# A change to a kernel

A Trainium2 kernel in raw Bass. Each change is traced through the code before it is run; then its result is given, and at the end why.

## The inputs

From the reference program:

~~~python
kernel_name = 'mk_adaln_attn_ffn_d1_seqx_r8_6bf23b'
~~~

The reference program's inputs, by name, type and shape:

~~~text
x: float32 [2, 512, 128]
cond_8: float32 [2, 8]
L0_cond_W_up: float32 [8, 256, 128]
L0_cond_b_up: float32 [8, 256]
L0_cond_W_gate: float32 [8, 256, 128]
L0_cond_b_gate: float32 [8, 256]
L0_cond_W_down: float32 [8, 128, 256]
L0_cond_b_down: float32 [8, 128]
L0_attn_Wq: float32 [128, 128]
L0_attn_bq: float32 [128]
L0_attn_Wk: float32 [128, 128]
L0_attn_bk: float32 [128]
L0_attn_Wv: float32 [128, 128]
L0_attn_bv: float32 [128]
L0_attn_Wo: float32 [128, 128]
L0_attn_bo: float32 [128]
L0_attn_conv_w: float32 [16, 16, 3]
L0_attn_conv_b: float32 [16]
L0_cond2_W_base: float32 [128, 128]
L0_cond2_b_base: float32 [128]
L0_cond2_As: float32 [8, 16, 128]
L0_cond2_Bs: float32 [8, 128, 16]
L0_ffn_wg: float32 [128, 8]
L0_ffn_w1: float32 [8, 128, 512]
L0_ffn_b1: float32 [8, 512]
L0_ffn_w2: float32 [8, 512, 128]
L0_ffn_b2: float32 [8, 128]
~~~

## The kernel

This version passes the check below. Parts that the changes do not touch are left out, as marked.

~~~python
import numpy as np
import concourse.bass as bass
from concourse import mybir
from contextlib import ExitStack
B, S, C = 2, 512, 128
H, DH, TAPS = 16, 8, 3
E, HE, HID = 8, 256, 512
T = B * S
NT = T // 128
QT = S // 128
G = 4
NG = H // G
U = G * QT
RING = 8
AHEAD = 4
TURN = 3
STAGES = 14
CAP = T // E
VW = 32
NJ = HID // 128
BQ, BK, BO, BB, CW = 0, 1, 2, 3, 4
CB = CW + H * TAPS
B1 = CB + H
WG = B1 + E * NJ
LW = WG + E
BV = LW + B
NCOLS = BV + C
WU, WGT, WD, EB = 0, HE, 2 * HE, 2 * HE + 2 * C
EW = EB + 5
ID, TRI, IO8, IP, IOTA = 0, 128, 256, 264, 272
NCONST = IOTA + E * CAP
def build(nc, cond, wexp, xT, wqkvo, lora, cols, b2row, w1, w2, consts, out):
    f32, f32r = mybir.dt.float32, mybir.dt.float32r
    u32 = mybir.dt.uint32
    ALU, ACT, AX = mybir.AluOpType, mybir.ActivationFunctionType, mybir.AxisListType
    with ExitStack() as ctx:
        def sb(name, shape, dt=f32):
            return ctx.enter_context(nc.sbuf_tensor(name, shape, dt))
        def sem(name):
            return ctx.enter_context(nc.semaphore(name))
        banks = [ctx.enter_context(nc.psum_tensor(n, [128, 512], f32))
                 for n in ("sc0", "sc1", "sc2", "sc3", "tp0", "tp1", "pvbank", "misc")]
        SC, TP, PV, MISC = banks[0:4], banks[4:6], banks[6], banks[7]
# ... lines 44 to 48 left out
        xTs = sb("xTs", [128, T])
# ... lines 50 to 52 left out
        weff = sb("weff", [128, B, 128])
        col = sb("col", [128, NCOLS])
# ... lines 55 to 57 left out
        cst = sb("cst", [128, NCONST])
        ones = sb("ones", [128, 128])
        ident, tri = cst[:, ID:ID + 128], cst[:, TRI:TRI + 128]
        RAW = sb("RAW", [128, NG, S])
        yT, q32 = RAW[:, 0:B, :], RAW[:, B, :]
        Qh = sb("Qh", [128, B, S], f32r)
        Ql = sb("Ql", [128, B, S], f32r)
        Kp = sb("Kp", [128, B, S + 2])
        V = sb("V", [128, B, QT, H, DH])
# ... lines 67 to 75 left out
        nbias = sb("nbias", [128, RING])
        Pb = sb("Pb", [128, RING, S])
        PT = sb("PT", [128, G, QT, S])
        rec = sb("rec", [128, NG, QT, G])
        O = sb("O", [128, QT, C])
        OT = sb("OT", [128, S])
        x1T = sb("x1T", [128, S])
        X1 = sb("X1", [128, NT, C])
        zT = sb("zT", [128, S])
        Zh = sb("Zh", [128, NT, C], f32r)
        Zl = sb("Zl", [128, NT, C], f32r)
        lg = sb("lg", [128, QT, E])
# ... lines 88 to 94 left out
        SR = sb("SR", [128, T])
        D = sb("D", [128, NT, T], f32r)
# ... lines 97 to 102 left out
        DT = flat[:, 0:1024]
        HT = [flat[:, 1024 + 512 * i:1536 + 512 * i].rearrange("p (j s) -> p j s", j=NJ) for i in range(2)]
        CT = flat[:, 2048:3072]
        OUT = flat[:, 3072:4096].rearrange("p (t m) -> p t m", t=NT)
# ... lines 107 to 115 left out
        def _(sp):
            sp.dma_start(condS[:, :], cond).then_inc(s["cond"], 16)
            sp.dma_start(xTs[:, :], xT).then_inc(s["xt"], 16)
            sp.wait_ge(s["cidx"], B)
            for b in range(B):
# ... lines 121 to 131 left out
        def _(pool):
            pool.memset(ones[:, :], 1.0).then_inc(s["ones"], 1)
            for b in range(B):
                pool.memset(Kp[:, b, 0:1], 0.0).then_inc(s["kpad"], 1)
                pool.memset(Kp[:, b, S + 1:S + 2], 0.0).then_inc(s["kpad"], 1)
            pool.memset(Vst[:, :, :, DH:DH + 1], 1.0).then_inc(s["vpad"], 1)
            pool.memset(Vst[:, :, :, DH + 1:VW], 0.0).then_inc(s["vpad"], 1)
            pool.wait_ge(s["cols"], 16)
            def fetch_taps(hd, o, n):
                src = col[:, CW + TAPS * o:CW + TAPS * (o + 1)] if isinstance(o, int) else \
                    col[:, bass.ds(CW + TAPS * o, TAPS)]
                pool.wait_ge(s["d"], hd)
                pool.tensor_copy(cwS[:, n, :], src).then_inc(s["cw"], 1)
            def low_half(hd, n):
                pool.wait_ge(s["cw"], hd + 3)
                pool.wait_ge(s["hi"], hd + 1)
                pool.tensor_tensor(Kl[:, n, :], kc[:, :], Kh[:, n, :].bitcast(f32), ALU.subtract)\
                    .then_inc(s["lo"], 1)
            def outer_taps(hd, b, n):
                pool.tensor_scalar(ta[:, :], Kp[:, b, 0:S], cwS[:, n, 0:1], 1.0, ALU.mult, ALU.mult)\
                    .then_inc(s["ac"], 1)
                pool.tensor_scalar(tc_[:, :], Kp[:, b, 2:S + 2], cwS[:, n, 2:3], 1.0, ALU.mult, ALU.mult)\
                    .then_inc(s["ac"], 1)
                pool.wait_ge(s["ac"], 2 * hd + 2)
                if not isinstance(hd, int) or hd >= 2:
                    pool.wait_ge(s["kc"], hd - 1)
                pool.tensor_tensor(td[:, n, :], ta[:, :], tc_[:, :], ALU.add).then_inc(s["d"], 1)
# ... lines 159 to 188 left out
        def _(act):
            act.dma_start(col[:, :], cols).then_inc(s["cols"], 16)
            act.dma_start(wq[:, :, :], wqkvo).then_inc(s["wq"], 16)
            act.dma_start(lo_w[:, :, :], lora).then_inc(s["lora"], 16)
            act.dma_start(cst[:, :], consts).then_inc(s["cst"], 16)
            def high_first(hd):
                act.wait_ge(s["kc"], hd + 1)
                act.activation(Kh[:, hd, :], kc[:, :], ACT.Copy).then_inc(s["hi"], 1)
# ... lines 197 to 199 left out
            for b in range(B):
# ... lines 201 to 212 left out
                act.wait_ge(s["qev"], b + 1)
                act.activation(Qh[:, b, :], q32[:, :], ACT.Copy).then_inc(s["qhi"], 1)
            high_first(1)
            def high_half(hd, n):
                act.wait_ge(s["kc"], hd + 1)
                act.wait_ge(s["sc"], QT * (hd - 1))
                act.activation(Kh[:, n, :], kc[:, :], ACT.Copy).then_inc(s["hi"], 1)
            def exp(n, k):
                act.wait_ge(s["mx"], n + 2)
                act.activation(Pb[:, k, :], Pb[:, k, :], ACT.Exp, bias=nbias[:, k:k + 1], scale=-1.0)\
                    .then_inc(s["ex"], 1)
            def stage_values(b, g):
                act.wait_ge(s["pv"], H * b + G * g + 1)
                src = V[:, b, :, bass.ds(G * g, G), :] if not isinstance(g, int) else \
                    V[:, b, :, G * g:G * g + G, :]
                act.activation(Vst[:, :, :, 0:DH], src, ACT.Copy).then_inc(s["vst"], 1)
            def after(b, k):
                tiles = slice(QT * b, QT * (b + 1))
                by_token = MISC[:, :].rearrange("p (t m) -> p t m", t=QT)
                if k == 4:
                    act.wait_ge(s["o2t"], b + 1)
                    act.activation(OT[:, :], MISC[:, :], ACT.Copy).then_inc(s["ote"], 1)
                elif k == 6:
                    act.wait_ge(s["xtr"], b + 1)
                    act.activation(X1[:, tiles, :], by_token, ACT.Copy).then_inc(s["xte"], 1)
                elif k == 8:
                    act.wait_ge(s["ztr"], b + 1)
                    act.activation(Zh[:, tiles, :], by_token, ACT.Copy).then_inc(s["zhi"], 1)
                elif k == 9:
                    act.wait_ge(s["nl"], b + 1)
                    act.activation(es[:, :, :], lg[:, :, :], ACT.Exp).then_inc(s["nla"], 1)
                elif k == 11:
                    act.wait_ge(s["srm"], b + 1)
                    act.activation(SR[:, S * b:S * (b + 1)], MISC[:, :], ACT.Copy).then_inc(s["sre"], 1)
            def unit(b, g, u):
                n = U * (NG * b + g) + u
                hd = H * b + G * g + u // QT
                if u % QT == 0 and (not isinstance(g, int) or hd + 2 < B * H):
                    high_half(hd + 2, (u // QT) % 2)
                if not isinstance(g, int) or n + AHEAD < U * NG * B:
                    exp(n + AHEAD, (u + AHEAD) % RING)
                if b == 1 and isinstance(g, int) and g == 0 and u >= 4:
                    after(0, u - 4)
                if u % 2 == 1:
                    act.wait_ge(s["tp"], n + 2)
                    act.activation(PT[:, u // QT % G, :, (u % QT) * 128:(u % QT + 1) * 128],
                                   TP[1][:, :].rearrange("p (k q) -> p k q", k=QT), ACT.Copy)\
                        .then_inc(s["eva"], 1)
                if u == 3:
                    stage_values(b, g)
            act.wait_ge(s["vev"], B)
            act.wait_ge(s["vpad"], 2)
            for k in range(AHEAD):
                exp(k, k)
            for u in range(TURN):
                unit(0, 0, u)
            with act.Fori(0, NG - 1) as g:
                for u in range(TURN, U + TURN):
                    unit(0, g, u)
            for u in range(TURN, U):
                unit(0, NG - 1, u)
            for u in range(U + TURN):
                unit(1, 0, u)
            with act.Fori(1, NG - 1) as g:
                for u in range(TURN, U + TURN):
                    unit(1, g, u)
            for u in range(TURN, U):
                unit(1, NG - 1, u)
            for k in range(STAGES):
# ... lines 282 to 284 left out
            for e in range(E):
                if e % 2 == 0:
# ... lines 287 to 289 left out
                    for j in range(NJ):
                        act.activation(HT[0][:, j, :], SC[2][:, j * 128:(j + 1) * 128], ACT.Relu,
                                       bias=col[:, B1 + NJ * e + j:B1 + NJ * e + j + 1]).then_inc(s["heva"], 1)
                act.wait_ge(s["eom"], e + 1)
                act.activation(EOh[:, e, :], TP[e % 2][:, 0:C], ACT.Copy).then_inc(s["eoh"], 1)
            act.wait_ge(s["cmb"], 1)
            act.activation(CT[:, 0:512], PV[:, :], ACT.Copy).then_inc(s["ctea"], 1)
        @block.vector
        def _(dve):
            dve.memset(nbias[:, 0:1], 0.0).then_inc(s["evd"], 1)
            dve.memset(nbias[:, 1:2], 0.0).then_inc(s["raw"], 1)
            dve.memset(nbias[:, 2:3], 0.0).then_inc(s["mx"], 1)
            dve.memset(spare[:, 0:2], 0.0).then_inc(s["spare"], 1)
            dve.wait_ge(s["cond"], 16)
            for b in range(B):
                dve.max(cmax[:, 8 * b:8 * b + 8], condS[:, E * b:E * b + E]).then_inc(s["cmax"], 1)
# ... lines 306 to 311 left out
            for b in range(B):
                dve.tensor_scalar(bs[:, b, :], lo_w[:, 1, :], col[:, LW + b:LW + b + 1], 2.0,
                                  ALU.mult, ALU.mult).then_inc(s["bsc"], 1)
            for b in range(B):
                dve.wait_ge(s[f"we{b}"], 16)
                dve.tensor_scalar(hb[:, b, :], we[:, b, EB:EB + 2], 0.5, None, ALU.mult).then_inc(s["hb"], 1)
            for b in range(B):
                dve.wait_ge(s["wefmm"], b + 1)
                dve.tensor_tensor(weff[:, b, :], MISC[:, 0:C], lo_w[:, 2, :], ALU.add).then_inc(s["wefe"], 1)
            def middle_tap(hd, b, o, n):
                at = CW + TAPS * o + 1
                w = col[:, at:at + 1] if isinstance(o, int) else col[:, bass.ds(at, 1)]
                dve.wait_ge(s["d"], hd + 1)
                dve.wait_ge(s["lo"], hd)
                dve.scalar_tensor_tensor(kc[:, :], Kp[:, b, 1:S + 1], w, td[:, n, :], ALU.mult, ALU.add)\
                    .then_inc(s["kc"], 1)
            for b in range(B):
# ... lines 329 to 334 left out
                for i in range(2):
                    dve.wait_ge(s["sm"], 2 * b + i + 1)
                    dve.wait_ge(s["mlp"], 4 * b + 3 + i)
                    dve.scalar_tensor_tensor(Hb[b][i], SC[2 + i][:, :], we[:, b, EB + 2 + i:EB + 3 + i],
                                             Sb_[b][i], ALU.add, ALU.mult).then_inc(s["hm"], 1)
                dve.wait_ge(s["ymm"], b + 1)
                dve.tensor_scalar(yT[:, b, :], TP[0][:, :], we[:, b, EB + 4:EB + 5], None, ALU.add)\
# ... lines 342 to 346 left out
                dve.tensor_scalar(q32[:, :], TP[1][:, :], col[:, BQ:BQ + 1], -float(DH) ** -0.5,
                                  ALU.add, ALU.mult).then_inc(s["qev"], 1)
                dve.wait_ge(s["vmm"], b + 1)
                bv = col[:, BV:BV + C].rearrange("p (h d) -> p h d", d=DH)
# ... lines 351 to 357 left out
            def maximum(n, k, o):
                cb = col[:, CB + o:CB + o + 1] if isinstance(o, int) else col[:, bass.ds(CB + o, 1)]
                dve.wait_ge(s["sc"], n + 1)
                dve.tensor_scalar(Pb[:, k, :], SC[k % 4][:, :], cb, None, ALU.subtract, ALU.min,
                                  accum_out=nbias[:, k:k + 1]).then_inc(s["mx"], 1)
            def raw_out(b, g):
                dve.wait_ge(s["pv"], H * b + G * g + G + 1)
                dst = RAW[:, g:g + 1, :] if isinstance(g, int) else RAW[:, bass.ds(g, 1), :]
                dve.tensor_copy(dst, PV[:, :].rearrange("p (a q) -> p a q", a=1)).then_inc(s["raw"], 1)
            def over_experts(a):
                return a.rearrange("p (t a) -> p t a", a=1).broadcast_to([128, QT, E])
            io8 = cst[:, IO8:IO8 + E].rearrange("p (a e) -> p a e", a=1).broadcast_to([128, QT, E])
            lmax, ssum, rs, gmax, idx, pos, keep, s1 = (r1[:, i, :] for i in range(8))
            def after(b, k):
                tiles = slice(QT * b, QT * (b + 1))
                n = [14 * b + (9 if k == 10 else 0)]
                def step(ins):
                    n[0] += 1
                    ins.then_inc(s["nr"], 1)
                    dve.wait_ge(s["nr"], n[0])
                if k < 4:
                    dve.wait_ge(s["otr"], NG * b + k + 1)
                    t = MISC[:, :].rearrange("p (j t w) -> p t j w", j=G, t=QT)
                    dve.reciprocal(rec[:, k, :, :], t[:, :, :, DH]).then_inc(s["rcp"], 1)
                    dve.wait_ge(s["rcp"], NG * b + k + 1)
                    r = rec[:, k, :, :].rearrange("p t (j a) -> p t j a", a=1)
                    dve.tensor_tensor(O[:, :, k * G * DH:(k + 1) * G * DH].rearrange("p t (j d) -> p t j d", d=DH),
                                      t[:, :, :, 0:DH], r.broadcast_to([128, QT, G, DH]), ALU.mult)\
                        .then_inc(s["on"], 1)
                elif k == 5:
                    dve.wait_ge(s["wo"], b + 1)
                    dve.scalar_tensor_tensor(x1T[:, :], MISC[:, :], col[:, BO:BO + 1], xTs[:, S * b:S * (b + 1)],
                                             ALU.add, ALU.add).then_inc(s["x1"], 1)
                elif k == 7:
                    dve.wait_ge(s["zmm"], b + 1)
                    dve.tensor_scalar(zT[:, :], MISC[:, :], col[:, BB:BB + 1], None, ALU.add).then_inc(s["zte"], 1)
                elif k == 8:
                    dve.wait_ge(s["zhi"], b + 1)
                    dve.tensor_tensor(Zl[:, tiles, :], MISC[:, :].rearrange("p (t m) -> p t m", t=QT),
                                      Zh[:, tiles, :].bitcast(f32), ALU.subtract).then_inc(s["zlo"], 1)
                elif k == 9:
                    L = MISC[:, 0:QT * E].rearrange("p (t e) -> p t e", e=E)
                    dve.wait_ge(s["lgm"], b + 1)
                    step(dve.tensor_reduce(lmax, L, AX.X, ALU.max))
                    dve.tensor_tensor(lg[:, :, :], L, over_experts(lmax), ALU.subtract).then_inc(s["nl"], 1)
                    dve.wait_ge(s["nla"], b + 1)
                    step(dve.tensor_reduce(ssum, es[:, :, :], AX.X, ALU.add))
# ... lines 405 to 409 left out
                    step(dve.tensor_reduce(idx, eq[:, :, :], AX.X, ALU.min))
                    step(dve.tensor_scalar(s1, idx, float(E), None, ALU.add))
                    dve.tensor_tensor(mask[:, tiles, :], io8, over_experts(s1), ALU.is_equal).then_inc(s["msk"], 1)
                elif k == 10:
                    dve.wait_ge(s["cum"], b + 1)
                    cum = MISC[:, 64:64 + QT * E].rearrange("p (t e) -> p t e", e=E)
                    step(dve.tensor_tensor(eq[:, :, :], cum, mask[:, tiles, :], ALU.mult))
                    step(dve.tensor_reduce(pos, eq[:, :, :], AX.X, ALU.add))
                    step(dve.tensor_scalar(keep, pos, float(CAP), None, ALU.is_le))
                    dve.tensor_tensor(gval[:, tiles], gmax, keep, ALU.mult).then_inc(s["rt"], 1)
                    step(dve.scalar_tensor_tensor(s1, idx, float(CAP), pos, ALU.mult, ALU.add))
                    step(dve.tensor_tensor(s1, s1, keep, ALU.mult))
                    dve.tensor_scalar(slot[:, tiles], s1, -1.0, None, ALU.add).then_inc(s["slt"], 1)
                    dve.wait_ge(s["slt"], b + 1)
                    for q in range(QT):
                        dve.tensor_scalar(diag[:, q, :], ident, slot[:, QT * b + q:QT * b + q + 1], None, ALU.mult)\
                            .then_inc(s["dg"], 1)
                elif k >= 11:
                    for t in {11: (0, 1), 12: (2,), 13: (3,)}.get(k, ()):
                        t += QT * b
                        dve.tensor_scalar(D[:, t, :], cst[:, IOTA:IOTA + T], slot[:, t:t + 1], None, ALU.is_equal)\
                            .then_inc(s["disp0"], 1)
            def unit(b, g, u):
                n = U * (NG * b + g) + u
                m, j = u + AHEAD, u // QT
                if not isinstance(g, int) or n + AHEAD < U * NG * B:
                    over = isinstance(g, int) and G * g + m // QT >= H
                    maximum(n + AHEAD, m % RING, G * g + m // QT - (H if over else 0))
                if b == 1 and isinstance(g, int) and g == 0 and u >= 4:
                    after(0, u - 4)
                if u % 2 == 0:
                    dve.wait_ge(s["tp"], n + 2)
                    dve.tensor_copy(PT[:, j % G, :, (u % QT) * 128:(u % QT + 1) * 128],
                                    TP[0][:, :].rearrange("p (k q) -> p k q", k=QT))\
                        .then_inc(s["evd"], 1)
                if u % QT == 2 and (not isinstance(g, int) or H * b + G * g + j + 3 < B * H):
                    over = isinstance(g, int) and G * g + j + 3 >= H
                    middle_tap(H * b + G * g + j + 3, b + 1 if over else b,
                               G * g + j + 3 - (H if over else 0), (j + 1) % 2)
                if u == U + 2:
                    if isinstance(g, int) and b:
                        dve.wait_ge(s["otr"], NG * b)
                    raw_out(b, g)
                elif u == 2 and b == 1:
                    raw_out(0, NG - 1)
            middle_tap(1, 0, 1, 1)
            for k in range(AHEAD):
                maximum(k, k, 0)
            middle_tap(2, 0, 2, 0)
            for u in range(TURN):
                unit(0, 0, u)
            with dve.Fori(0, NG - 1) as g:
                for u in range(TURN, U + TURN):
                    unit(0, g, u)
            for u in range(TURN, U):
                unit(0, NG - 1, u)
            dve.wait_ge(s["cst"], 16)
            for u in range(U + TURN):
                unit(1, 0, u)
            with dve.Fori(1, NG - 1) as g:
                for u in range(TURN, U + TURN):
                    unit(1, g, u)
            for u in range(TURN, U):
                unit(1, NG - 1, u)
            raw_out(1, NG - 1)
            for k in range(STAGES):
                after(1, k)
            dve.wait_ge(s["dsp"], 2)
            dve.tensor_copy(DT[:, 512:1024], SC[1][:, :]).then_inc(s["dted"], 1)
            dve.wait_ge(s["sre"], B)
            def spread(e):
                dve.tensor_scalar(D[:, e, :], SR[:, :], cst[:, IP + e:IP + e + 1], None, ALU.is_equal)\
                    .then_inc(s["dt2"], 1)
# ... lines 483 to 495 left out
            dve.wait_ge(s["cmb"], 2)
            dve.tensor_copy(CT[:, 512:1024], MISC[:, :]).then_inc(s["cted"], 1)
            for t in range(NT):
                dve.wait_ge(s["ftr"], t // QT + 1)
                bank = SC[t // QT]
                dve.scalar_tensor_tensor(OUT[:, t, :], bank[:, (t % QT) * 128:(t % QT + 1) * 128],
                                         gval[:, t:t + 1], X1[:, t, :], ALU.mult, ALU.add).then_inc(s["fo"], 1)
        @block.tensor
        def _(pe):
            pe.wait_ge(s["lora"], 16)
            for b in range(B):
                pe.wait_ge(s["bsc"], b + 1)
                if b:
                    pe.wait_ge(s["wefe"], b)
                pe.matmul(MISC[:, 0:C], lo_w[:, 0, :], bs[:, b, :], start=True, stop=True).then_inc(s["wefmm"], 1)
            pe.wait_ge(s["xt"], 16)
            pe.wait_ge(s["wq"], 16)
            for b in range(B):
# ... lines 514 to 525 left out
                for i in range(2):
                    pe.wait_ge(s["hm"], 2 * b + i + 1)
                    mm = pe.matmul(TP[0][:, :], we[:, b, WD + i * C:WD + (i + 1) * C], Hb[b][i],
                                   start=(i == 0), stop=(i == 1))
                mm.then_inc(s["ymm"], 1)
                pe.wait_ge(s["yev"], b + 1)
                if b:
                    pe.wait_ge(s["kev"], b)
                pe.matmul(PV[:, :], wq[:, 1, :], yT[:, b, :], start=True, stop=True).then_inc(s["kmm"], 1)
                if b:
                    pe.wait_ge(s["qev"], b)
                pe.matmul(TP[1][:, :], wq[:, 0, :], yT[:, b, :], start=True, stop=True).then_inc(s["qmm"], 1)
                if b == 0:
                    pe.wait_ge(s["wefe"], B)
                else:
                    pe.wait_ge(s["vev"], b)
                for k in range(QT):
                    mm = pe.matmul(MISC[:, k * 128:(k + 1) * 128], yT[:, b, k * 128:(k + 1) * 128], wq[:, 2, :],
                                   start=True, stop=True)
                mm.then_inc(s["vmm"], 1)
            def scores(n, hd, b, u):
                k, q = u % 4, u % QT
                qh, ql = Qh[:, b, q * 128:(q + 1) * 128], Ql[:, b, q * 128:(q + 1) * 128]
                h2 = (u // QT) % 2
                if q == 0:
                    pe.wait_ge(s["hi"], hd + 1)
                    pe.wait_ge(s["lo"], hd + 1)
                pe.wait_ge(s["mx"], n - 2)
                pe.matmul(SC[k][:, :], ql, Kh[:, h2, :], start=True, stop=False)
                pe.matmul(SC[k][:, :], qh, Kl[:, h2, :], start=False, stop=False)
                pe.matmul(SC[k][:, :], qh, Kh[:, h2, :], start=False, stop=True).then_inc(s["sc"], 1)
            def outputs(hd, j, gi):
                pe.wait_ge(s["evd"], 2 * hd + 3)
                pe.wait_ge(s["eva"], 2 * hd + 3)
                if j == 0:
                    pe.wait_ge(s["vst"], gi + 1)
                    pe.wait_ge(s["raw"], gi + 1)
                for k in range(QT):
                    for t in range(QT):
                        mm = pe.matmul(PV[32 * t:32 * t + VW, 128 * j:128 * (j + 1)], Vst[:, k, j, :],
                                       PT[:, j, k, 128 * t:128 * (t + 1)], start=(k == 0), stop=(k == QT - 1))
                mm.then_inc(s["pv"], 1)
            def after(b, k):
                def turn(src, name):
                    for q in range(QT):
                        mm = pe.transpose(MISC[:, q * 128:(q + 1) * 128], src(q), ident)
                    mm.then_inc(s[name], 1)
                if k < 4:
                    if k:
                        pe.wait_ge(s["on"], NG * b + k)
                    elif b:
                        pe.wait_ge(s["sre"], b)
                    pe.wait_ge(s["raw"], NG * (b + 1) + 1)
                    turn(lambda j: RAW[:, k, j * 128:(j + 1) * 128], "otr")
                elif k == 4:
                    pe.wait_ge(s["on"], NG * (b + 1))
                    turn(lambda q: O[:, q, :], "o2t")
                elif k == 5:
                    pe.wait_ge(s["ote"], b + 1)
                    pe.matmul(MISC[:, :], wq[:, 3, :], OT[:, :], start=True, stop=True).then_inc(s["wo"], 1)
                elif k == 6:
                    pe.wait_ge(s["x1"], b + 1)
                    turn(lambda q: x1T[:, q * 128:(q + 1) * 128], "xtr")
                elif k == 7:
                    pe.wait_ge(s["xte"], b + 1)
                    pe.matmul(MISC[:, :], weff[:, b, :], x1T[:, :], start=True, stop=True).then_inc(s["zmm"], 1)
                elif k == 8:
                    pe.wait_ge(s["zte"], b + 1)
                    turn(lambda q: zT[:, q * 128:(q + 1) * 128], "ztr")
                elif k == 9:
                    pe.wait_ge(s["zlo"], b + 1)
                    for q in range(QT):
                        mm = pe.matmul(MISC[:, q * E:(q + 1) * E], zT[:, q * 128:(q + 1) * 128],
                                       col[:, WG:WG + E], start=True, stop=True)
                    mm.then_inc(s["lgm"], 1)
                elif k == 10:
                    pe.wait_ge(s["msk"], b + 1)
                    for q in range(QT):
                        t = QT * b + q
                        for p in range(t + 1):
                            mm = pe.matmul(MISC[:, 64 + q * E:64 + (q + 1) * E], ones[:, :] if p < t else tri,
                                           mask[:, p, :], start=(p == 0), stop=(p == t))
                    mm.then_inc(s["cum"], 1)
                elif k == 11:
                    pe.wait_ge(s["dg"], QT * (b + 1))
                    pe.matmul(MISC[:, :], ones[:, :], diag, start=True, stop=True).then_inc(s["srm"], 1)
            def unit(b, g, u):
                gi = NG * b + g
                n, m = U * gi + u, u + AHEAD
                if not isinstance(g, int) or n + AHEAD < U * NG * B:
                    over = isinstance(g, int) and G * g + m // QT >= H
                    scores(n + AHEAD, H * b + G * g + m // QT, b + 1 if over else b, m)
                pe.wait_ge(s["ex"], n + 2)
                pe.wait_ge(s["evd" if u % 2 == 0 else "eva"], (U // 2) * gi + u // 2 + 1)
                for k in range(QT):
                    mm = pe.transpose(TP[u % 2][:, k * 128:(k + 1) * 128],
                                      Pb[:, u % RING, k * 128:(k + 1) * 128], ident)
                mm.then_inc(s["tp"], 1)
                if u % QT == 1 and not (isinstance(g, int) and b + g == 0 and u == 1):
                    outputs(H * b + G * g + u // QT - 1, (u // QT - 1) % G, gi - (1 if u == 1 else 0))
                if b == 1 and isinstance(g, int) and g == 0 and u >= 3:
                    after(0, u - 3)
            pe.wait_ge(s["cst"], 16)
            pe.wait_ge(s["ones"], 1)
            pe.wait_ge(s["hm"], 2 * B)
            pe.transpose(TP[0][:, 0:128], ones[:, :], ident).then_inc(s["tp"], 1)
            pe.transpose(TP[0][:, 128:256], ones[:, :], ident).then_inc(s["pv"], 1)
            for k in range(AHEAD):
                if k == 0:
                    pe.wait_ge(s["qhi"], B)
                    pe.wait_ge(s["qlo"], B)
# ... lines 637 to 641 left out
                pe.matmul(SC[k][:, :], qh, Kl[:, 0, :], start=False, stop=False)
                pe.matmul(SC[k][:, :], qh, Kh[:, 0, :], start=False, stop=True).then_inc(s["sc"], 1)
            for u in range(TURN):
                unit(0, 0, u)
            with pe.Fori(0, NG - 1) as g:
                for u in range(TURN, U + TURN):
                    unit(0, g, u)
            for u in range(TURN, U):
                unit(0, NG - 1, u)
            for u in range(U + TURN):
                unit(1, 0, u)
            with pe.Fori(1, NG - 1) as g:
                for u in range(TURN, U + TURN):
                    unit(1, g, u)
            for u in range(TURN, U):
                unit(1, NG - 1, u)
            outputs(B * H - 1, G - 1, B * NG - 1)
            for k in range(STAGES):
                after(1, k)
            for h in range(2):
                for t in range(NT):
# ... lines 663 to 666 left out
                    mm = pe.matmul(SC[h][:, :], Zh[:, t, :], D[:, t, 512 * h:512 * (h + 1)],
                                   start=False, stop=(t == NT - 1))
                mm.then_inc(s["dsp"], 1)
            def up(e):
                pe.wait_ge(s["dtea"], 1)
                pe.wait_ge(s["dted"], 1)
                if e >= 2:
                    pe.wait_ge(s[("heva", "hevd")[e % 2]], NJ * (e // 2))
                for j in range(NJ):
                    mm = pe.matmul(SC[2 + e % 2][:, j * 128:(j + 1) * 128], w1s[:, e, j * 128:(j + 1) * 128],
                                   DT[:, e * CAP:(e + 1) * CAP], start=True, stop=True)
                mm.then_inc(s["hmm"], 1)
            def down(e):
                pe.wait_ge(s[("heva", "hevd")[e % 2]], NJ * (e // 2 + 1))
                if e >= 2:
                    pe.wait_ge(s["eol"], e - 1)
                bank = TP[e % 2][:, 0:C]
                pe.matmul(bank, ones[0:1, :], b2s[0:1, e * C:(e + 1) * C], start=True, stop=False)
                for j in range(NJ):
                    mm = pe.matmul(bank, HT[e % 2][:, j, :], w2s[:, e, j, :], start=False, stop=(j == NJ - 1))
                mm.then_inc(s["eom"], 1)
            def combine(e):
                pe.wait_ge(s["eol"], e + 1)
                pe.wait_ge(s["dt2"], e + 1)
                for h, bank in enumerate((PV, MISC)):
                    pe.matmul(bank[:, :], EOl[:, e, :], D[:, e, 512 * h:512 * (h + 1)], start=(e == 0), stop=False)
                    mm = pe.matmul(bank[:, :], EOh[:, e, :], D[:, e, 512 * h:512 * (h + 1)],
                                   start=False, stop=(e == E - 1))
                    if e == E - 1:
                        mm.then_inc(s["cmb"], 1)
            pe.wait_ge(s["w1"], 16)
            pe.wait_ge(s["w2"], 16)
            pe.wait_ge(s["b2"], 16)
            pe.wait_ge(s["sre"], B)
            up(0)
            for e in range(E):
# ... lines 703 to 714 left out
def kernel(**a):
# ... lines 716 to 753 left out
    args = [nc.dram_tensor(k, v.shape, mybir.dt.from_np(v.dtype), kind="ExternalInput").ap()
            for k, v in arrays.items()]
    out = nc.dram_tensor("out", (T, C), mybir.dt.float32, kind="ExternalOutput").ap()
# ... lines 757 to 760 left out
~~~

## The check

Each version is built for the chip and then run in the instruction-level simulator with its race detector on. The run must end, and the outputs must be finite and agree with the reference within bounds. A version can fail by a data race, a semaphore race, a deadlock, NaN or inf, wrong values, a read of memory that it has not written, or a refusal by the build. The simulator fills memory that was never written with NaN and refuses most reads of bytes that still belong to an earlier tile.

## Change 1, to the kernel above

~~~diff
--- before.py
+++ after.py
@@ -13,8 +13,11 @@
 U = G * QT
 RING = 8
 AHEAD = 4
-TURN = 3
-STAGES = 14
+TURN = 5
+STAGES = 10
+AT_PE = {(0, 5): 0, (0, 7): 1, (0, 9): 2, (0, 11): 3, (0, 13): 4, (0, 16): 5, (NG - 1, 5): 6, (NG - 1, 8): 7}
+AT_ACT = {(0, 6): 0, (0, 10): 2, (0, 14): 4, (0, 17): 5, (NG - 1, 10): 7}
+AT_DVE = {(0, 8): 1, (0, 12): 3, (0, 15): 4, (0, 17): 5, (NG - 1, 6): 6, (NG - 1, 8): 8, (NG - 1, 11): 9}
 CAP = T // E
 VW = 32
 NJ = HID // 128
@@ -58,8 +61,9 @@
         cst = sb("cst", [128, NCONST])
         ones = sb("ones", [128, 128])
         ident, tri = cst[:, ID:ID + 128], cst[:, TRI:TRI + 128]
-        RAW = sb("RAW", [128, NG, S])
-        yT, q32 = RAW[:, 0:B, :], RAW[:, B, :]
+        RAW = sb("RAW", [128, S])
+        q32 = RAW
+        yT = sb("yT", [128, B, S])
         Qh = sb("Qh", [128, B, S], f32r)
         Ql = sb("Ql", [128, B, S], f32r)
         Kp = sb("Kp", [128, B, S + 2])
@@ -76,12 +80,11 @@
         nbias = sb("nbias", [128, RING])
         Pb = sb("Pb", [128, RING, S])
         PT = sb("PT", [128, G, QT, S])
-        rec = sb("rec", [128, NG, QT, G])
+        rec = sb("rec", [128, QT, G])
         O = sb("O", [128, QT, C])
         OT = sb("OT", [128, S])
-        x1T = sb("x1T", [128, S])
+        x1T, zT = yT[:, 0, :], yT[:, 1, :]
         X1 = sb("X1", [128, NT, C])
-        zT = sb("zT", [128, S])
         Zh = sb("Zh", [128, NT, C], f32r)
         Zl = sb("Zl", [128, NT, C], f32r)
         lg = sb("lg", [128, QT, E])
@@ -229,37 +232,37 @@
             def after(b, k):
                 tiles = slice(QT * b, QT * (b + 1))
                 by_token = MISC[:, :].rearrange("p (t m) -> p t m", t=QT)
-                if k == 4:
+                if k == 0:
                     act.wait_ge(s["o2t"], b + 1)
                     act.activation(OT[:, :], MISC[:, :], ACT.Copy).then_inc(s["ote"], 1)
-                elif k == 6:
+                elif k == 2:
                     act.wait_ge(s["xtr"], b + 1)
                     act.activation(X1[:, tiles, :], by_token, ACT.Copy).then_inc(s["xte"], 1)
-                elif k == 8:
+                elif k == 4:
                     act.wait_ge(s["ztr"], b + 1)
                     act.activation(Zh[:, tiles, :], by_token, ACT.Copy).then_inc(s["zhi"], 1)
-                elif k == 9:
+                elif k == 5:
                     act.wait_ge(s["nl"], b + 1)
                     act.activation(es[:, :, :], lg[:, :, :], ACT.Exp).then_inc(s["nla"], 1)
-                elif k == 11:
+                elif k == 7:
                     act.wait_ge(s["srm"], b + 1)
                     act.activation(SR[:, S * b:S * (b + 1)], MISC[:, :], ACT.Copy).then_inc(s["sre"], 1)
             def unit(b, g, u):
                 n = U * (NG * b + g) + u
                 hd = H * b + G * g + u // QT
-                if u % QT == 0 and (not isinstance(g, int) or hd + 2 < B * H):
-                    high_half(hd + 2, (u // QT) % 2)
-                if not isinstance(g, int) or n + AHEAD < U * NG * B:
-                    exp(n + AHEAD, (u + AHEAD) % RING)
-                if b == 1 and isinstance(g, int) and g == 0 and u >= 4:
-                    after(0, u - 4)
                 if u % 2 == 1:
                     act.wait_ge(s["tp"], n + 2)
                     act.activation(PT[:, u // QT % G, :, (u % QT) * 128:(u % QT + 1) * 128],
                                    TP[1][:, :].rearrange("p (k q) -> p k q", k=QT), ACT.Copy)\
                         .then_inc(s["eva"], 1)
+                if not isinstance(g, int) or n + AHEAD < U * NG * B:
+                    exp(n + AHEAD, (u + AHEAD) % RING)
+                if u % QT == 0 and (not isinstance(g, int) or hd + 2 < B * H):
+                    high_half(hd + 2, (u // QT) % 2)
                 if u == 3:
                     stage_values(b, g)
+                if b == 1 and isinstance(g, int):
+                    after(0, AT_ACT.get((g, u)))
             act.wait_ge(s["vev"], B)
             act.wait_ge(s["vpad"], 2)
             for k in range(AHEAD):
@@ -268,14 +271,14 @@
                 unit(0, 0, u)
             with act.Fori(0, NG - 1) as g:
                 for u in range(TURN, U + TURN):
-                    unit(0, g, u)
+                    unit(0, g + u // U, u % U)
             for u in range(TURN, U):
                 unit(0, NG - 1, u)
             for u in range(U + TURN):
-                unit(1, 0, u)
+                unit(1, u // U, u % U)
             with act.Fori(1, NG - 1) as g:
                 for u in range(TURN, U + TURN):
-                    unit(1, g, u)
+                    unit(1, g + u // U, u % U)
             for u in range(TURN, U):
                 unit(1, NG - 1, u)
             for k in range(STAGES):
@@ -299,6 +302,7 @@
             dve.memset(nbias[:, 0:1], 0.0).then_inc(s["evd"], 1)
             dve.memset(nbias[:, 1:2], 0.0).then_inc(s["raw"], 1)
             dve.memset(nbias[:, 2:3], 0.0).then_inc(s["mx"], 1)
+            dve.memset(nbias[:, 3:4], 0.0).then_inc(s["on"], 1)
             dve.memset(spare[:, 0:2], 0.0).then_inc(s["spare"], 1)
             dve.wait_ge(s["cond"], 16)
             for b in range(B):
@@ -361,41 +365,46 @@
                 dve.tensor_scalar(Pb[:, k, :], SC[k % 4][:, :], cb, None, ALU.subtract, ALU.min,
                                   accum_out=nbias[:, k:k + 1]).then_inc(s["mx"], 1)
             def raw_out(b, g):
-                dve.wait_ge(s["pv"], H * b + G * g + G + 1)
-                dst = RAW[:, g:g + 1, :] if isinstance(g, int) else RAW[:, bass.ds(g, 1), :]
-                dve.tensor_copy(dst, PV[:, :].rearrange("p (a q) -> p a q", a=1)).then_inc(s["raw"], 1)
+                dve.wait_ge(s["pv"], H * b + G * g + 1)
+                dve.wait_ge(s["otr"], NG * b + g)
+                dve.tensor_copy(RAW[:, :], PV[:, :]).then_inc(s["raw"], 1)
+            def normalise(b, g):
+                dve.wait_ge(s["otr"], NG * b + g + 1)
+                t = MISC[:, :].rearrange("p (j t w) -> p t j w", j=G, t=QT)
+                dve.reciprocal(rec[:, :, :], t[:, :, :, DH]).then_inc(s["rcp"], 1)
+                dve.wait_ge(s["rcp"], NG * b + g)
+                r = rec[:, :, :].rearrange("p t (j a) -> p t j a", a=1)
+                if isinstance(g, int):
+                    at = (g - 1) % NG * G * DH
+                    dst = O[:, :, at:at + G * DH]
+                else:
+                    dst = O[:, :, bass.ds(G * DH * (g - 1), G * DH)]
+                dve.tensor_tensor(dst.rearrange("p t (j d) -> p t j d", d=DH),
+                                  t[:, :, :, 0:DH], r.broadcast_to([128, QT, G, DH]), ALU.mult)\
+                    .then_inc(s["on"], 1)
             def over_experts(a):
                 return a.rearrange("p (t a) -> p t a", a=1).broadcast_to([128, QT, E])
             io8 = cst[:, IO8:IO8 + E].rearrange("p (a e) -> p a e", a=1).broadcast_to([128, QT, E])
             lmax, ssum, rs, gmax, idx, pos, keep, s1 = (r1[:, i, :] for i in range(8))
             def after(b, k):
                 tiles = slice(QT * b, QT * (b + 1))
-                n = [14 * b + (9 if k == 10 else 0)]
+                n = [14 * b + (9 if k == 6 else 0)]
                 def step(ins):
                     n[0] += 1
                     ins.then_inc(s["nr"], 1)
                     dve.wait_ge(s["nr"], n[0])
-                if k < 4:
-                    dve.wait_ge(s["otr"], NG * b + k + 1)
-                    t = MISC[:, :].rearrange("p (j t w) -> p t j w", j=G, t=QT)
-                    dve.reciprocal(rec[:, k, :, :], t[:, :, :, DH]).then_inc(s["rcp"], 1)
-                    dve.wait_ge(s["rcp"], NG * b + k + 1)
-                    r = rec[:, k, :, :].rearrange("p t (j a) -> p t j a", a=1)
-                    dve.tensor_tensor(O[:, :, k * G * DH:(k + 1) * G * DH].rearrange("p t (j d) -> p t j d", d=DH),
-                                      t[:, :, :, 0:DH], r.broadcast_to([128, QT, G, DH]), ALU.mult)\
-                        .then_inc(s["on"], 1)
-                elif k == 5:
+                if k == 1:
                     dve.wait_ge(s["wo"], b + 1)
-                    dve.scalar_tensor_tensor(x1T[:, :], MISC[:, :], col[:, BO:BO + 1], xTs[:, S * b:S * (b + 1)],
+                    dve.scalar_tensor_tensor(x1T, MISC[:, :], col[:, BO:BO + 1], xTs[:, S * b:S * (b + 1)],
                                              ALU.add, ALU.add).then_inc(s["x1"], 1)
-                elif k == 7:
+                elif k == 3:
                     dve.wait_ge(s["zmm"], b + 1)
-                    dve.tensor_scalar(zT[:, :], MISC[:, :], col[:, BB:BB + 1], None, ALU.add).then_inc(s["zte"], 1)
-                elif k == 8:
+                    dve.tensor_scalar(zT, MISC[:, :], col[:, BB:BB + 1], None, ALU.add).then_inc(s["zte"], 1)
+                elif k == 4:
                     dve.wait_ge(s["zhi"], b + 1)
                     dve.tensor_tensor(Zl[:, tiles, :], MISC[:, :].rearrange("p (t m) -> p t m", t=QT),
                                       Zh[:, tiles, :].bitcast(f32), ALU.subtract).then_inc(s["zlo"], 1)
-                elif k == 9:
+                elif k == 5:
                     L = MISC[:, 0:QT * E].rearrange("p (t e) -> p t e", e=E)
                     dve.wait_ge(s["lgm"], b + 1)
                     step(dve.tensor_reduce(lmax, L, AX.X, ALU.max))
@@ -410,7 +419,7 @@
                     step(dve.tensor_reduce(idx, eq[:, :, :], AX.X, ALU.min))
                     step(dve.tensor_scalar(s1, idx, float(E), None, ALU.add))
                     dve.tensor_tensor(mask[:, tiles, :], io8, over_experts(s1), ALU.is_equal).then_inc(s["msk"], 1)
-                elif k == 10:
+                elif k == 6:
                     dve.wait_ge(s["cum"], b + 1)
                     cum = MISC[:, 64:64 + QT * E].rearrange("p (t e) -> p t e", e=E)
                     step(dve.tensor_tensor(eq[:, :, :], cum, mask[:, tiles, :], ALU.mult))
@@ -424,9 +433,8 @@
                     for q in range(QT):
                         dve.tensor_scalar(diag[:, q, :], ident, slot[:, QT * b + q:QT * b + q + 1], None, ALU.mult)\
                             .then_inc(s["dg"], 1)
-                elif k >= 11:
-                    for t in {11: (0, 1), 12: (2,), 13: (3,)}.get(k, ()):
-                        t += QT * b
+                elif k in (8, 9):
+                    for t in range(QT * b + 2 * (k - 8), QT * b + 2 * (k - 7)):
                         dve.tensor_scalar(D[:, t, :], cst[:, IOTA:IOTA + T], slot[:, t:t + 1], None, ALU.is_equal)\
                             .then_inc(s["disp0"], 1)
             def unit(b, g, u):
@@ -435,8 +443,8 @@
                 if not isinstance(g, int) or n + AHEAD < U * NG * B:
                     over = isinstance(g, int) and G * g + m // QT >= H
                     maximum(n + AHEAD, m % RING, G * g + m // QT - (H if over else 0))
-                if b == 1 and isinstance(g, int) and g == 0 and u >= 4:
-                    after(0, u - 4)
+                if b == 1 and isinstance(g, int):
+                    after(0, AT_DVE.get((g, u)))
                 if u % 2 == 0:
                     dve.wait_ge(s["tp"], n + 2)
                     dve.tensor_copy(PT[:, j % G, :, (u % QT) * 128:(u % QT + 1) * 128],
@@ -446,12 +454,11 @@
                     over = isinstance(g, int) and G * g + j + 3 >= H
                     middle_tap(H * b + G * g + j + 3, b + 1 if over else b,
                                G * g + j + 3 - (H if over else 0), (j + 1) % 2)
-                if u == U + 2:
-                    if isinstance(g, int) and b:
-                        dve.wait_ge(s["otr"], NG * b)
-                    raw_out(b, g)
-                elif u == 2 and b == 1:
-                    raw_out(0, NG - 1)
+                if not (isinstance(g, int) and b + g == 0):
+                    if u == 2:
+                        raw_out(b, g)
+                    elif u == 4:
+                        normalise(b, g)
             middle_tap(1, 0, 1, 1)
             for k in range(AHEAD):
                 maximum(k, k, 0)
@@ -460,18 +467,19 @@
                 unit(0, 0, u)
             with dve.Fori(0, NG - 1) as g:
                 for u in range(TURN, U + TURN):
-                    unit(0, g, u)
+                    unit(0, g + u // U, u % U)
             for u in range(TURN, U):
                 unit(0, NG - 1, u)
             dve.wait_ge(s["cst"], 16)
             for u in range(U + TURN):
-                unit(1, 0, u)
+                unit(1, u // U, u % U)
             with dve.Fori(1, NG - 1) as g:
                 for u in range(TURN, U + TURN):
-                    unit(1, g, u)
+                    unit(1, g + u // U, u % U)
             for u in range(TURN, U):
                 unit(1, NG - 1, u)
-            raw_out(1, NG - 1)
+            raw_out(1, NG)
+            normalise(1, NG)
             for k in range(STAGES):
                 after(1, k)
             dve.wait_ge(s["dsp"], 2)
@@ -565,40 +573,41 @@
                         mm = pe.matmul(PV[32 * t:32 * t + VW, 128 * j:128 * (j + 1)], Vst[:, k, j, :],
                                        PT[:, j, k, 128 * t:128 * (t + 1)], start=(k == 0), stop=(k == QT - 1))
                 mm.then_inc(s["pv"], 1)
+            def turn(src, name):
+                for q in range(QT):
+                    mm = pe.transpose(MISC[:, q * 128:(q + 1) * 128], src(q), ident)
+                mm.then_inc(s[name], 1)
+            def by_token(b, g):
+                pe.wait_ge(s["on"], NG * b + g)
+                if b and not isinstance(g, int):
+                    pe.wait_ge(s["nl"], 1)
+                elif b and g:
+                    pe.wait_ge(s["sre" if g == NG else "nl"], 1)
+                pe.wait_ge(s["raw"], NG * b + g + 1)
+                turn(lambda j: RAW[:, j * 128:(j + 1) * 128], "otr")
             def after(b, k):
-                def turn(src, name):
-                    for q in range(QT):
-                        mm = pe.transpose(MISC[:, q * 128:(q + 1) * 128], src(q), ident)
-                    mm.then_inc(s[name], 1)
-                if k < 4:
-                    if k:
-                        pe.wait_ge(s["on"], NG * b + k)
-                    elif b:
-                        pe.wait_ge(s["sre"], b)
-                    pe.wait_ge(s["raw"], NG * (b + 1) + 1)
-                    turn(lambda j: RAW[:, k, j * 128:(j + 1) * 128], "otr")
-                elif k == 4:
-                    pe.wait_ge(s["on"], NG * (b + 1))
+                if k == 0:
+                    pe.wait_ge(s["on"], NG * (b + 1) + 1)
                     turn(lambda q: O[:, q, :], "o2t")
-                elif k == 5:
+                elif k == 1:
                     pe.wait_ge(s["ote"], b + 1)
                     pe.matmul(MISC[:, :], wq[:, 3, :], OT[:, :], start=True, stop=True).then_inc(s["wo"], 1)
-                elif k == 6:
+                elif k == 2:
                     pe.wait_ge(s["x1"], b + 1)
                     turn(lambda q: x1T[:, q * 128:(q + 1) * 128], "xtr")
-                elif k == 7:
+                elif k == 3:
                     pe.wait_ge(s["xte"], b + 1)
-                    pe.matmul(MISC[:, :], weff[:, b, :], x1T[:, :], start=True, stop=True).then_inc(s["zmm"], 1)
-                elif k == 8:
+                    pe.matmul(MISC[:, :], weff[:, b, :], x1T, start=True, stop=True).then_inc(s["zmm"], 1)
+                elif k == 4:
                     pe.wait_ge(s["zte"], b + 1)
                     turn(lambda q: zT[:, q * 128:(q + 1) * 128], "ztr")
-                elif k == 9:
+                elif k == 5:
                     pe.wait_ge(s["zlo"], b + 1)
                     for q in range(QT):
                         mm = pe.matmul(MISC[:, q * E:(q + 1) * E], zT[:, q * 128:(q + 1) * 128],
                                        col[:, WG:WG + E], start=True, stop=True)
                     mm.then_inc(s["lgm"], 1)
-                elif k == 10:
+                elif k == 6:
                     pe.wait_ge(s["msk"], b + 1)
                     for q in range(QT):
                         t = QT * b + q
@@ -606,7 +615,7 @@
                             mm = pe.matmul(MISC[:, 64 + q * E:64 + (q + 1) * E], ones[:, :] if p < t else tri,
                                            mask[:, p, :], start=(p == 0), stop=(p == t))
                     mm.then_inc(s["cum"], 1)
-                elif k == 11:
+                elif k == 7:
                     pe.wait_ge(s["dg"], QT * (b + 1))
                     pe.matmul(MISC[:, :], ones[:, :], diag, start=True, stop=True).then_inc(s["srm"], 1)
             def unit(b, g, u):
@@ -623,8 +632,10 @@
                 mm.then_inc(s["tp"], 1)
                 if u % QT == 1 and not (isinstance(g, int) and b + g == 0 and u == 1):
                     outputs(H * b + G * g + u // QT - 1, (u // QT - 1) % G, gi - (1 if u == 1 else 0))
-                if b == 1 and isinstance(g, int) and g == 0 and u >= 3:
-                    after(0, u - 3)
+                if u == 3 and not (isinstance(g, int) and b + g == 0):
+                    by_token(b, g)
+                if b == 1 and isinstance(g, int):
+                    after(0, AT_PE.get((g, u)))
             pe.wait_ge(s["cst"], 16)
             pe.wait_ge(s["ones"], 1)
             pe.wait_ge(s["hm"], 2 * B)
@@ -645,17 +656,18 @@
                 unit(0, 0, u)
             with pe.Fori(0, NG - 1) as g:
                 for u in range(TURN, U + TURN):
-                    unit(0, g, u)
+                    unit(0, g + u // U, u % U)
             for u in range(TURN, U):
                 unit(0, NG - 1, u)
             for u in range(U + TURN):
-                unit(1, 0, u)
+                unit(1, u // U, u % U)
             with pe.Fori(1, NG - 1) as g:
                 for u in range(TURN, U + TURN):
-                    unit(1, g, u)
+                    unit(1, g + u // U, u % U)
             for u in range(TURN, U):
                 unit(1, NG - 1, u)
             outputs(B * H - 1, G - 1, B * NG - 1)
+            by_token(1, NG)
             for k in range(STAGES):
                 after(1, k)
             for h in range(2):
~~~

### Trace

1. Hunks in order.
   - Constants: `TURN` 3 to 5, `STAGES` 14 to 10, and new tables `AT_PE`, `AT_ACT`, `AT_DVE` keyed by (g, u).
   - Buffers: `RAW` shrinks to [128, S] and `q32` names it. `yT` becomes its own tensor, `rec` loses its NG dimension, and `x1T` and `zT` become halves of `yT`.
   - ACT: `after` is renumbered, `unit` reordered (PT evacuation, exp, high_half), and stages are looked up in `AT_ACT`. Loops call `unit(.., g + u // U, u % U)`.
   - DVE: one extra memset on `nbias[:, 3:4]` increments `on`. `raw_out` is rewritten with an `otr` wait, `normalise` is new, `after` is renumbered, and both new calls sit in `unit` at u == 2 and u == 4. The tail gets `raw_out(1, NG)` and `normalise(1, NG)`.
   - PE: `turn` is hoisted, `by_token` is new (waits `on`, `nl` or `sre`, `raw`; writes MISC; increments `otr`), `after` is renumbered, `by_token` is called at u == 3, and the tail gets `by_token(1, NG)`.

2. Sizes. G = 4, QT = 4, so U = 16; NG = 4. The new `yT` costs 4096 bytes per partition. `RAW` falls from 8192 to 2048 and the removed `x1T` and `zT` free 4096 more, so space shrinks. No space question arises.

3. Do the buffer names stay legal? `q32[:, :]` works on the tensor `RAW`. `yT[:, b, :]` has the shape [128, 512] as before. `x1T` and `zT` are access patterns, and the users that dropped `[:, :]` pass them whole. `yT` is last read by the V matmuls of the prologue, long before stage 1 of batch 0. These close on shape and on time.

4. Does `after(0, None)` do harm? When the key is absent `.get` gives None. Every comparison `k == 0` and so on is false, and `k in (8, 9)` is false. On DVE only `tiles`, `n` and `step` are built. Nothing is issued.

5. ACT reorder. In unit n, odd u waits `tp >= n + 2`. One `tp` comes from the dummy transpose, so this asks for unit n's transposes. Those need `ex >= n + 2` and `scores(n + AHEAD)` ahead of them on PE. `exp(n)` was issued AHEAD units earlier, and `scores(n + 4)` needs `hi` and `lo` for head (n + 4) // 4, whose high_half was issued at an earlier multiple of four. Unit n's transposes therefore do not need this unit's exp or high_half. The order does not block itself.

6. Loop mapping, batch 0. The prologue runs u = 0..4 with g = 0. For `unit(0, 0, 2)` the condition `not (isinstance(g, int) and b + g == 0)` is false, so no raw_out, by_token or normalise runs there. Inside the Fori, with g counting 0, 1, 2, u runs 5..20; u = 16..20 become `unit(0, g + 1, 0..4)`. Here `g + 1` is a loop expression and not an int, so the new calls are emitted. The first trip therefore reaches `raw_out(0, 1)`, then on PE `by_token(0, 1)`, then `normalise(0, 1)`.

7. `pv` in `raw_out(0, 1)`: it waits for H*0 + 4*1 + 1 = 5. The dummy PE transpose gives 1, and `outputs` for heads 0 to 3 give 4 more. The last, head 3, comes at PE unit(0, 1, 1). This wait is met.

8. `otr` in `raw_out(0, 1)`: `dve.wait_ge(s["otr"], NG * b + g)` asks for 1. Who has incremented `otr` by then? The only printed increment is `turn(..., "otr")` in `by_token`. The first such call is `by_token(0, 1)`, which first waits `on >= 1` (met by the new memset's increment) and then `raw >= NG * 0 + 1 + 1 = 2`. `raw` has 1 from the memset of `nbias[:, 1:2]`, and its next increment is the tensor_copy of `raw_out(0, 1)` itself, behind the `otr` wait. DVE waits for PE and PE waits for DVE.

9. Could a seed of `otr` hide in omitted lines? The new waits are all consistent with a seed: `normalise(0, 1)` asks `otr >= 2`, one more than its own transpose provides. The change adds a seed for `on` but none for `otr`, and the two dummy transposes still increment only `tp` and `pv`. In the kernel before the change, DVE stage k = 0 waits `otr >= NG * b + k + 1 = 1` before reading MISC after the first `turn`. In the tail the same wait asks 5 for batch 1: had an omitted line already supplied 1, that wait would have passed before batch 1's transposes, making a race in a version that passes. So a hidden seed contradicts the passing code, and the diff touches no omitted line to add one.

10. What does the standstill look like? DVE stops in `raw_out(0, 1)`, unit(0, 1, 2), so the next maximum is not issued. PE stops at unit(0, 1, 3) or earlier on its `raw` or score waits. ACT then starves on `mx` or `tp`. Nothing outside these engines increments `raw` or `otr` in the printed lines. The hang is certain on any schedule.

11. The batch 1 tables, for completeness. `AT_PE` holds (0, 16): 5, and `AT_ACT` and `AT_DVE` hold (0, 17): 5. The calls are now `unit(1, u // U, u % U)` for u in 0..20, so u = 16 gives (1, 0) and u = 17 gives (1, 1). With U = 16 the second index never reaches 16, and stage 5 of batch 0 is issued on no engine.

12. What follows from that? `by_token(1, 1)` has an int g = 1 and waits `nl >= 1`. `nl` is incremented only in DVE stage 5. Batch 0's is never issued, and batch 1's comes in the tail, behind `normalise(1, 1)`, which waits for an `otr` that `by_token(1, 1)` would give. This is a second, independent deadlock, and it holds even if `otr` were seeded.

13. Other places, briefly. `normalise` uses `rcp >= NG * b + g`: calls (0, 1), (0, 2), (0, 3), (1, 0) and so on number 1, 2, 3, 4, which matches with no seed. The `on` waits match the seed: (b, g) asks NG * b + g, and stage 0 asks 5 after four normalises plus the seed. In (g - 1) % NG for g = 0 and g = NG, slice 3 of `O` is chosen, correctly. The new DVE operands are SBUF and PSUM with one tensor from PSUM, which the Trainium skill's PSUM page allows. The new semaphore increments on `on` come from DVE alone.

14. Weighing. No build refusal is evident, and nothing before the first group's turnover reads wrong data. The first fault met is the `raw`/`otr` cycle between `raw_out(0, 1)` and `by_token(0, 1)`, certain on every schedule. The unreachable stage 5 keys would stop the run later in the same way. The forecast is that the run does not end.

Verdict before the run: it deadlocks (chance of passing: 3 in 100).

### Result

The version deadlocked.

~~~text
DeadlockException: Deadlock detected!
simulate(): machine quiescent with 18 timeline(s) still parked — deadlock:
  Core 0: DVE waits for PE, PE waits for DVE.
  The program has branches, so an instruction said to be still to come may never run.
  Core 0: DVE is stuck at I-1283 (TensorCopy, kernel.py:370): s_otr (Sem151) is 0 and must be >= 1. PE I-2300 (Matmult, kernel.py:578) would add 
~~~

## Trying a fix

Step 8 found this: DVE, at line 370, needs `s_otr` at 1; it is 0, and PE's line 578 would add, though the message is cut there. A PE seed supplies it. Step 12's stage 5 keys and stage 6's missing `on` wait are mended too.

~~~diff
--- before.py
+++ after.py
@@ -16,7 +16,7 @@
 TURN = 5
 STAGES = 10
-AT_PE = {(0, 5): 0, (0, 7): 1, (0, 9): 2, (0, 11): 3, (0, 13): 4, (0, 16): 5, (NG - 1, 5): 6, (NG - 1, 8): 7}
-AT_ACT = {(0, 6): 0, (0, 10): 2, (0, 14): 4, (0, 17): 5, (NG - 1, 10): 7}
-AT_DVE = {(0, 8): 1, (0, 12): 3, (0, 15): 4, (0, 17): 5, (NG - 1, 6): 6, (NG - 1, 8): 8, (NG - 1, 11): 9}
+AT_PE = {(0, 5): 0, (0, 7): 1, (0, 9): 2, (0, 11): 3, (0, 13): 4, (1, 0): 5, (NG - 1, 5): 6, (NG - 1, 8): 7}
+AT_ACT = {(0, 6): 0, (0, 10): 2, (0, 14): 4, (1, 1): 5, (NG - 1, 10): 7}
+AT_DVE = {(0, 8): 1, (0, 12): 3, (0, 15): 4, (1, 1): 5, (NG - 1, 6): 6, (NG - 1, 8): 8, (NG - 1, 11): 9}
 CAP = T // E
 VW = 32
@@ -610,4 +610,5 @@
                 elif k == 6:
                     pe.wait_ge(s["msk"], b + 1)
+                    pe.wait_ge(s["on"], NG * B)
                     for q in range(QT):
                         t = QT * b + q
@@ -642,4 +643,5 @@
             pe.transpose(TP[0][:, 0:128], ones[:, :], ident).then_inc(s["tp"], 1)
             pe.transpose(TP[0][:, 128:256], ones[:, :], ident).then_inc(s["pv"], 1)
+            pe.transpose(TP[0][:, 256:384], ones[:, :], ident).then_inc(s["otr"], 1)
             for k in range(AHEAD):
                 if k == 0:
~~~

With the seed, `raw_out` finds its count and each `normalise` waits for its own transposes. Keys (1, 0) and (1, 1) issue stage 5 before `by_token(1, 1)` needs `nl`. Stage 6 now waits for `on` at 8, the seed plus seven normalises, so its matmuls cannot overwrite MISC under `normalise(1, 3)`. The counts close in both batches; hidden aliases of `RAW` or `yT` remain the main risk. Chance of passing: 84 in 100.

The patched version passed the check.

The run confirms that the patched version ends with correct outputs and no race; it was not run on a chip. The patch cures the `otr` fault and gives up no part of the change. In batch 1 the `on` wait is already met, since stage 0 there waits for 9. Neither the new keys nor the `on` wait was run without the other hunks, so neither is proven needed by a run.

## Why change 1 failed

The rule comes from the code and the message: a wait must be reachable without the waiter's own later increment. At the first copy the `otr` wait protects nothing, because no `by_token` transpose has read `RAW` yet. From `raw_out(0, 2)` on, where it asks for 2, it means that the preceding transposes have finished.

Before the change `RAW` had a slot per group, so `raw_out` waited for `otr` only in batch 1, with `NG * b` = 4, which batch 0's transposes supply.

Stage 6 has a rule of its own, read from the code and not from a run: a writer of `MISC` has to wait for its last reader. Before the change no normalisation lay between a batch's `msk` and its cumulative matmuls. With the stage 5 keys mended, `normalise(1, 3)` comes after batch 0's `msk`, so the `msk` wait no longer covers it, and the patch orders it by `on`.

A chip would hang too, since the Trainium skill's page on debugging hangs lists an unsatisfiable set of semaphore waits as a cause of hangs (not run there).

The trace in hindsight. The forecast was right, and step 8 decided it. Step 9 had to argue that no left-out line holds the seed; the reported value 0 settles that.

Steps 11 and 12 named a second deadlock. The failing run stopped earlier, so it was not shown by a run. The patched version lacks it, with keys `(1, 0)` and `(1, 1)`. Step 13's `rcp`, `on` and slice counts recount correctly.

The trace missed one more gap. Once the stage 5 keys are mended as in the patch, no wait that the changed version prints keeps stage 6's matmuls of batch 0, issued at PE unit `(NG - 1, 5)`, behind the reads of `MISC` in `normalise(1, 3)`. The `raw` wait in `outputs` there covers only the copy before them. The patched version waits for `on` to reach `NG * B`, which is 8, the count that `normalise(1, 3)` completes. With the unreachable keys the gap stays hidden, because the first `msk` would come only in the tail, behind `normalise(1, 3)`. No run had the mended keys without the `on` wait, so this race was not shown by a run.

To carry over. When a change turns a multi-slot buffer into a single one and adds a reuse wait, run the first trip with real semaphore values: a count offset by one needs either a seed increment or a wait lowered by one. When loop indices are renormalised with `u // U, u % U`, check that every table key can still occur. When work is interleaved over a shared bank, check each write to it against the last reader.
